# A change to a kernel

A Trainium2 kernel in Tile. Each change is traced through the code before it is run; then its result is given, and at the end why.

## The inputs

From the reference program:

~~~python
kernel_name = 'mk_conv_preact_d2_conv_nchw32_5b27bc'
~~~

The reference program's inputs, by name, type and shape:

~~~text
x: float32 [8, 32, 128, 128]
L0_conv_dct_w: float32 [256, 8, 1, 1]
L0_conv_w1: float32 [256, 256, 1, 1]
L0_conv_w2: float32 [256, 1, 3, 3]
L0_conv_w3: float32 [256, 256, 1, 1]
L0_conv_w4: float32 [256, 1, 3, 3]
L0_conv_w5: float32 [256, 256, 1, 1]
L0_conv_w6: float32 [256, 1, 3, 3]
L0_conv_inv_dct_w: float32 [256, 8, 1, 1]
L0_conv_agg_w: float32 [32, 256, 1, 1]
L1_conv_kernel: float32 [5, 5]
~~~

## The kernel

This version passes the check below. Parts that the changes do not touch are left out, as marked.

~~~python
from collections import deque
from contextlib import ExitStack
import concourse.bass as bass
import concourse.tile as tile
from concourse import mybir
from concourse._compat import with_exitstack
F32 = mybir.dt.float32
BF16 = mybir.dt.bfloat16
U32 = mybir.dt.uint32
AF = mybir.ActivationFunctionType
ALU = mybir.AluOpType
ORDERED = {mybir.EngineType.PE, mybir.EngineType.DVE, mybir.EngineType.Activation}
P = 128
C, K, H, W = 32, 8, 128, 128
CK = C * K
NO = 25
R = 8
NS = H // R
TW = 12
NT = 11
QW = TW + 4
HR = 38
HX = W + 4
SR = 6
EPS = 1e-5
C_ID = 2
C_B = 132
C_G = C_B + 152
C_G2 = C_G + 128
C_M32 = C_G2 + 32
C_M16 = C_M32 + 32
C_Q = C_M16 + 16
C_BASE = C_Q + 1
C_N = C_BASE + 4
# ... lines 35 to 51 left out
):
    nc = tc.nc
    NB = x.shape[0]
    const = ctx.enter_context(tc.tile_pool(name="const", bufs=1))
    keep = ctx.enter_context(tc.tile_pool(name="keep", bufs=1))
    xnp = ctx.enter_context(tc.tile_pool(name="xn", bufs=1))
    work = ctx.enter_context(tc.tile_pool(name="work", bufs=2))
    dram = ctx.enter_context(
        tc.tile_pool(name="dram", bufs=2, space=bass.MemoryType.DRAM)
    )
    ps_x = ctx.enter_context(
        tc.tile_pool(name="ps_x", bufs=5, space=bass.MemoryType.PSUM)
    )
    ps_d = ctx.enter_context(
        tc.tile_pool(name="ps_d", bufs=1, space=bass.MemoryType.PSUM)
    )
    def load_image(b, *engines):
        xn = xnp.tile([P, HR, HX], F32, name=f"xn_{b}", tag="xn")
        for rg in range(4):
            engine = engines[rg % len(engines)]
            s = slice(C * rg, C * (rg + 1))
            lo = 32 * rg - 3
            a, z = max(lo, 0), min(lo + HR, H)
            engine.dma_start(xn[s, a - lo : z - lo, 2 : 2 + W], x[b, :, a:z, :])
            for r in range(HR):
                y = lo + r
                if y < 0 or y >= H:
                    y = min(max(y, 0), H - 1)
                    engine.dma_start(
                        xn[s, r : r + 1, 2 : 2 + W], x[b, :, y : y + 1, :]
                    )
        return xn
    first = load_image(0, nc.scalar, nc.sync)
    cst = const.tile([P, C_N], F32, name="cst")
    nc.sync.dma_start(cst, consts)
    ident = cst[:, C_ID : C_ID + P]
    lw1 = const.tile([P, 2, CK], F32, name="lw1")
    lw3 = const.tile([P, 2, CK], F32, name="lw3")
    lw5 = const.tile([P, 2, CK], F32, name="lw5")
    ldct = const.tile([P, 2, 64], F32, name="ldct")
    lagg = const.tile([P, 2, C], F32, name="lagg")
    dwd = const.tile([P, 3, 2, 4, 3, C], F32, name="dwd")
    tb = [const.tile([P, 4, 4, W], F32, name=f"t{i}") for i in range(3)]
    tv = [const.tile([P, R + 2, W + 2], F32, name=f"tv{i}") for i in range(3)]
    for t in tv:
        nc.gpsimd.memset(t, 0.0)
    dwv = const.tile([P, 3, 9], F32, name="dwv")
    for n, w in enumerate((w2, w4, w6)):
        nc.sync.dma_start(dwv[:, n], w[P:CK].rearrange("p o a b -> p (o a b)"))
    band = const.tile([P, 5, P], F32, name="band")
    kb = const.tile([P, 25], F32, name="kb")
    ones = const.tile([C, P], F32, name="ones")
    nc.gpsimd.memset(ones, 1.0)
    neg = const.tile([P, 60], F32, name="neg")
    nc.vector.memset(neg, 0.0)
    nc.vector.tensor_copy(neg[:, 28:32], cst[:, C_B + 24 : C_B + 24 + P : 32])
    nplace = const.tile([P, 1], F32, name="nplace")
    nc.vector.tensor_scalar(nplace, cst[:, C_Q : C_Q + 1], -1.0, None, op0=ALU.mult)
    inner = const.tile([P, 2], F32, name="inner")
    for i in range(2):
        nc.vector.tensor_reduce(
            inner[:, i : i + 1],
            cst[:, C_M32 + 3 * i : C_M32 + C : 4],
            axis=mybir.AxisListType.X,
            op=ALU.add,
        )
    nc.vector.tensor_scalar(inner, inner, -1.0, 1.0, op0=ALU.mult, op1=ALU.add)
    with tc.tile_pool(name="setup", bufs=1) as sp:
        dwt = sp.tile([P, 3, 4, 9], F32, name="dwt")
        for n, w in enumerate((w2, w4, w6)):
# ... lines 122 to 127 left out
            for u in range(2):
                for dy in range(3):
                    s = slice(C * (u + dy), C * (u + dy + 1))
                    nc.gpsimd.tensor_tensor(
                        dwd[s, n, u],
                        cst[s, C_M32 : C_M32 + C]
                        .unsqueeze(1)
                        .unsqueeze(1)
                        .to_broadcast([C, 4, 3, C]),
                        dwt[s, n, :, 3 * dy : 3 * dy + 3].unsqueeze(3).to_broadcast([C, 4, 3, C]),
                        ALU.mult,
                    )
    xbp = ctx.enter_context(tc.tile_pool(name="xb", bufs=2))
    accp = ctx.enter_context(tc.tile_pool(name="acc", bufs=1))
    ps_dw = ctx.enter_context(
        tc.tile_pool(name="ps_dw", bufs=1, space=bass.MemoryType.PSUM)
    )
    dsum = keep.tile([P, R + 2, W + 2], F32, name="dsum")
    nc.gpsimd.memset(dsum, 0.0)
    held = set()
    xtd, xbd, idxd, x1d, stats = {}, {}, {}, {}, {}
    queues = {"D": deque(), "A": deque(), "P": deque(), "Q": deque()}
    PAIR = 1.95
    pairs = [0]
    now = [0]
    def push(task):
        want = next(task, None)
        if want:
            which, cost, *wait = want
            queues[which].append((cost, task, now[0] + (wait[0] if wait else 0)))
    def run(which, credit=1e9):
        q, took = queues[which], 0.0
        for _ in range(len(q) if which != "D" else 1000):
            i = next(
                (
                    i
                    for i, (c, _, at) in enumerate(q)
                    if at <= now[0] and (c != PAIR or pairs[0] < 2)
                ),
                None,
            )
            if i is None or took >= credit:
                break
            cost, task, _ = q[i]
            del q[i]
            took += cost
            pairs[0] += cost == PAIR
            push(task)
        if which == "Q":
            pairs[0] = 0
        return took
    def inverse_std(dst, var, tmp):
        nc.vector.tensor_scalar(tmp, var, EPS, None, op0=ALU.add)
        yield "A", 0
        nc.scalar.activation(tmp, tmp, AF.Sqrt)
        yield "D", 0.1
        nc.vector.reciprocal(dst, tmp)
    def group_stats(mv, name):
        lhsT = cst[:, C_G : C_G + P]
        mr = work.tile([P, 2], F32, name=f"mr_{name}", tag="mr")
        tmp = work.tile([P, 2], F32, name=f"tmp_{name}", tag="stmp")
        yield "P", 0
        pm = ps_x.tile([P, 512], F32, name=f"pm_{name}", tag="x")
        nc.tensor.matmul(pm[:, 0:1], lhsT, mv[:, 0:1], start=True, stop=True)
        nc.scalar.copy(mr[:, 0:1], pm[:, 0:1])
        yield "D", 0.3
        nc.vector.tensor_sub(tmp[:, 0:1], mv[:, 0:1], mr[:, 0:1])
# ... lines 195 to 198 left out
        pv = ps_x.tile([P, 512], F32, name=f"pv_{name}", tag="x")
# ... lines 200 to 204 left out
    def weights():
        natural, kc = {}, None
        for i, (name, w) in enumerate((("w1", w1), ("w3", w3), ("w5", w5))):
            t = accp.tile([P, 2, R * W // 2], F32, name=f"nat_{name}", tag=f"acc{i + 1}0")
# ... lines 209 to 212 left out
        kc = accp.tile([P, 2, R * W // 2], F32, name="w1_kc", tag="acc31")
# ... lines 214 to 219 left out
        for name, dst in (("w1", lw1), ("w3", lw3), ("w5", lw5)):
            for g in range(2):
                yield "P", 0
                ps = ps_x.tile([P, 512], F32, name=f"ps_{name}_{g}", tag="x")
# ... lines 224 to 230 left out
    def mixes():
        dq = work.tile([P, 2, K], F32, name="dq", tag="dq", bufs=1)
# ... lines 233 to 238 left out
        m8 = work.tile([P, 8], F32, name="m8", tag="m16", bufs=1)
        yield "D", 1.0, 10
        nc.vector.tensor_reduce(
            m8,
            cst[:, C_M32 : C_M32 + C].rearrange("p (a c) -> p c a", c=8),
            axis=mybir.AxisListType.X,
            op=ALU.add,
        )
        for m in range(2):
            nc.vector.tensor_tensor(
                ldct[:, m].rearrange("p (c i) -> p c i", i=K),
                m8.unsqueeze(2).to_broadcast([P, 8, K]),
                dq[:, m].unsqueeze(1).to_broadcast([P, 8, K]),
                ALU.mult,
            )
        iv = work.tile([P, 2, K], F32, name="iv", tag="iv", bufs=1)
        nc.sync.dma_start(iv, inv_w.rearrange("(m p) k a b -> p m (k a b)", p=P))
        ag = work.tile([C, CK], F32, name="ag", tag="xr")
        nc.sync.dma_start(ag, agg_w.rearrange("c i a b -> c (i a b)"))
        for m in range(2):
            yield "D", 0.5
            ib = work.tile([P, P], F32, name=f"ib_{m}", tag="xm")
            nc.vector.tensor_tensor(
                ib.rearrange("p (c k) -> p c k", k=K),
                cst[:, C_M16 : C_M16 + 16].unsqueeze(2).to_broadcast([P, 16, K]),
                iv[:, m].unsqueeze(1).to_broadcast([P, 16, K]),
                ALU.mult,
            )
            yield "P", 0
            ps = ps_x.tile([P, 512], F32, name=f"ps_ag_{m}", tag="x")[:, :C]
            nc.tensor.transpose(ps, ag[:, m * P : (m + 1) * P], ident[:C, :C])
            agt = work.tile([P, C], F32, name=f"agt_{m}", tag="agt")
            nc.scalar.copy(agt, ps)
            yield "P", 0
            ps2 = ps_x.tile([P, 512], F32, name=f"ps_ia_{m}", tag="x")[:, :C]
            nc.tensor.matmul(ps2, ib, agt, start=True, stop=True)
            nc.scalar.copy(lagg[:, m], ps2)
    def bands():
        nc.sync.dma_start(kb, k5.rearrange("a b -> (a b)").partition_broadcast(P))
        for dx in range(5):
            yield "D", 1.8
            nc.vector.tensor_scalar(
                band[:, dx], cst[:, 0:P], kb[:, dx : dx + 1], None, op0=ALU.mult
            )
            for i in range(1, 5):
                nc.vector.scalar_tensor_tensor(
                    band[:, dx],
                    cst[:, i : i + P],
                    kb[:, 5 * i + dx : 5 * i + dx + 1],
                    band[:, dx],
                    op0=ALU.mult,
                    op1=ALU.add,
                )
    def prep(b):
        xn = load_image(b, nc.gpsimd) if b else first
        yield "P", 0
        yield "D", 5.5
        st = work.tile([P, 8, 6], F32, name=f"st_{b}", tag="st")
        for i in range(8):
            nc.vector.bn_stats(
                st[:, i], xn[:, 3 + 4 * i : 7 + 4 * i, 2 : 2 + W]
            )
        mv = work.tile([P, 2], F32, name=f"mv_{b}", tag="mv")
        nc.vector.bn_aggr(mv, st.rearrange("p a b -> p (a b)"))
        yield "A", 0
        nc.scalar.copy(xn[:, :, 0:2], xn[:, :, 2:3].to_broadcast([P, HR, 2]))
        nc.scalar.copy(
            xn[:, :, 2 + W :], xn[:, :, 1 + W : 2 + W].to_broadcast([P, HR, 2])
        )
        mr = yield from group_stats(mv, f"a{b}")
        nc.vector.tensor_scalar(
            xn, xn, mr[:, 0:1], mr[:, 1:2], op0=ALU.subtract, op1=ALU.mult
        )
        push(sources(b, xn))
        idx = work.tile([P, 4, 8, K, 4], U32, name=f"idx_{b}", tag="idx", bufs=1)
        sq = dram.tile([NO // 2, 4, HR - 2, HX], F32, name=f"sq_{b}", tag="sq")
        for i in range((HR - 2) // SR):
            pd = ps_d.tile([P, SR // 2, HX], F32, name=f"pd_{b}_{i}", tag="pd")
            for aa in ((2, 4), (0, 0), (1, 1), (3, 2), (4, 3), (5, 5)):
                yield "D", PAIR
                push(squares(b, i, pd, xn, aa, sq, idx))
    def sources(b, xn):
        xl = dram.tile([H, W, C], F32, name=f"xl_{b}", tag="xl")
        for r in range(0, 32, 4):
            yield "P", 0
            pt = ps_x.tile([P, 4, P], F32, name=f"px_{b}_{r}", tag="x")
            for q in range(4):
                nc.tensor.transpose(pt[:, q], xn[:, 3 + r + q, 2 : 2 + W], ident)
            xs = work.tile([P, 4, P], F32, name=f"xs_{b}_{r}", tag="ct")
            nc.scalar.copy(xs, pt)
            for q in range(4):
                nc.gpsimd.dma_start(
                    xl.rearrange("(g r) x c -> r x g c", g=4)[r + q],
                    xs[:, q].rearrange("p (g c) -> p g c", c=C),
                )
        xt = xtd[b] = dram.tile([H, QW, NT, C], F32, name=f"xtd_{b}", tag="xtd")
        for j in range(QW):
            ta, tz = (1 if j < 2 else 0), (NT if j < 10 else NT - 1)
            xa = TW * ta + j - 2
            nc.gpsimd.dma_start(
                xt[:, j, ta:tz], xl[:, xa : xa + TW * (tz - ta - 1) + 1 : TW]
            )
        for ja, jz, t, at in ((0, 2, 0, 0), (10, QW, NT - 1, W - 1)):
            nc.gpsimd.dma_start(
                xt[:, ja:jz, t], xl[:, at : at + 1].to_broadcast([H, jz - ja, C])
            )
    def squares(b, i, pd, xn, aa, sq, idx):
        r0 = SR * i
        ds = []
        for e in range(2):
            o = 13 + 2 * aa[e] + e
            dy, dx = o // 5 - 2, o % 5 - 2
            ca, cz = max(0, -dx), min(HX, HX - dx)
            df = work.tile([P, SR, HX], F32, name=f"df_{b}_{i}_{o}", tag="df", bufs=4)
            nc.vector.tensor_sub(
                df[:, :, ca:cz],
                xn[:, r0 : r0 + SR, ca:cz],
                xn[:, r0 + dy : r0 + dy + SR, ca + dx : cz + dx],
            )
            ds.append((df, ca, cz))
        yield "A", 0
        for df, ca, cz in ds:
            nc.scalar.activation(df[:, :, ca:cz], df[:, :, ca:cz], AF.Square)
        yield "Q", 0
        for e in range(2):
            for h in range(2):
                df, ca, cz = ds[e]
                j = 2 * e + h
                nc.tensor.matmul(
                    pd[C * j : C * (j + 1), :, ca:cz],
                    neg[:, 28 - 4 * aa[e] : 60 - 4 * aa[e]],
                    df[:, SR // 2 * h : SR // 2 * (h + 1), ca:cz],
                    start=aa[0] == 2,
                    stop=aa[0] == 5,
                    skip_group_check=True,
                )
        if aa[0] < 5:
            return
        sm = work.tile([P, SR // 2, HX], F32, name=f"sm_{b}_{i}", tag="sm", bufs=1)
        nc.scalar.copy(sm, pd)
        for e in range(2):
            for h in range(2):
                j = 2 * e + h
                nc.gpsimd.dma_start(
                    sq[e::2, :, r0 + SR // 2 * h : r0 + SR // 2 * (h + 1)].rearrange(
                        "o g r x -> o g (r x)"
                    ),
                    sm[C * j : C * j + 24].rearrange("p r x -> p (r x)"),
                )
        q = {1: 0, 3: 1, 4: 2, 5: 3}.get(i)
        if q is not None:
            push(costs(b, q, sq, idx))
    def costs(b, i, sq, idx):
        yield "A", 0, 2
        while held:
            yield "A", 0, 1
        held.add(b)
        nc.gpsimd.dma_start(
            dsum[52:100, :, 1 : 1 + W],
# ... lines 398 to 407 left out
        v = work.tile([P, R, W + 2], F32, name=f"v_{b}_{i}", tag="v", bufs=1)
# ... lines 409 to 411 left out
        if i == 0:
            nc.vector.scalar_tensor_tensor(
                v[:, 0], dsum[:, 0], inner[:, 0:1], dsum[:, 1], op0=ALU.mult, op1=ALU.add
            )
        r1 = R - 1 if i == 3 else R
        nc.vector.tensor_add(v[:, :r1], v[:, :r1], dsum[:, 2 : 2 + r1])
        if i == 3:
            nc.vector.scalar_tensor_tensor(
                v[:, r1], dsum[:, R + 1], inner[:, 1:2], v[:, r1], op0=ALU.mult, op1=ALU.add
            )
        nc.vector.tensor_add(cost, v[:, :, 0:W], v[:, :, 1 : 1 + W])
        nc.vector.tensor_add(cost, cost, v[:, :, 2 : 2 + W])
        for h in range(0, R, 4):
            yield "P", 0
            pt = ps_x.tile([P, 4, P], F32, name=f"pt_{b}_{i}_{h}", tag="x")
            for q in range(4):
                nc.tensor.transpose(pt[:, q], cost[:, h + q], ident)
            if h:
                held.clear()
            ct = work.tile([P, 4, P], F32, name=f"ct_{b}_{i}_{h}", tag="ct")
            nc.scalar.copy(ct[:, :, 0 : 4 * NO], pt[:, :, 0 : 4 * NO])
            mx = work.tile([P, 16, K], F32, name=f"mx_{b}_{i}_{h}", tag="mx")
            for q in range(4):
                yield "D", 1.85
                y = 8 * i + h + q
                for rg in range(4):
                    c25 = ct[:, q, rg : rg + 4 * NO - 3 : 4]
                    nc.vector.max(mx[:, 4 * q + rg], c25)
                    nc.vector.max_index(
                        idx[:, rg, y // 4, :, y % 4], mx[:, 4 * q + rg], c25
                    )
        push(places(b, idx, i))
    def places(b, idx, i):
        if i == 0:
            idxd[b] = dram.tile([4, 8, K * 4, W], BF16, name=f"idxd_{b}", tag="idxd")
        yield "D", 2.6
        oc = work.tile([P, R, W + 2], F32, name=f"oc_{b}_{i}", tag="v", bufs=1)
        oc = oc.rearrange("p r w -> p (r w)")
        o, ct = oc[:, 0:256], oc[:, 256:512]
        nc.vector.tensor_copy(
            o.rearrange("p (g z) -> p g z", g=4),
            idx[:, :, 2 * i : 2 * i + 2].rearrange("p g s k y -> p g (s k y)"),
        )
        nc.vector.tensor_scalar(ct, o, 5.0, None, op0=ALU.is_ge)
        for lim in (10.0, 15.0, 20.0):
            nc.vector.scalar_tensor_tensor(ct, o, lim, ct, op0=ALU.is_ge, op1=ALU.add)
        nc.vector.scalar_tensor_tensor(o, ct, float(QW - 5), o, op0=ALU.mult, op1=ALU.add)
        o3 = o.rearrange("p (s y) -> p s y", y=4)
        nc.vector.tensor_tensor(
            o3,
            o3,
            cst[:, C_BASE : C_BASE + 4].unsqueeze(1).to_broadcast([P, 64, 4]),
            ALU.add,
        )
        yield "P", 0
        for h in range(2):
            pt = ps_x.tile([P, 512], F32, name=f"pi_{b}_{i}_{h}", tag="x")
            nc.tensor.transpose(pt[:, :P], o[:, h * P : (h + 1) * P], ident)
            li = work.tile([P, P], BF16, name=f"li_{b}_{i}_{h}", tag="li")
            nc.scalar.copy(li, pt[:, :P])
            nc.gpsimd.dma_start(
                idxd[b][2 * h : 2 * h + 2, 2 * i : 2 * i + 2].rearrange("g s k x -> g (s k) x"),
                li,
            )
        ready.add((b, i))
        if i == 3:
            ready.add(b)
    ready = set()
    xbs, xts, ibs, selss = {}, {}, {}, {}
    def gather_load(b, s4, g):
        if g == 0:
            xt = xts[b, s4] = work.tile([P, NT, C], F32, name=f"xt_{b}_{s4}", tag="xt", bufs=3)
            ys = [min(max(4 * s4 - 2 + r, 0), H - 1) for r in range(8)]
            if ys[7] - ys[0] == 7:
                nc.gpsimd.dma_start(
                    xt.rearrange("p t c -> p (t c)"),
                    xtd[b][ys[0] : ys[0] + 8].rearrange("r x t c -> (r x) (t c)"),
                )
            else:
                for r, y in enumerate(ys):
                    nc.gpsimd.dma_start(
                        xt[QW * r : QW * (r + 1)].rearrange("p t c -> p (t c)"),
                        xtd[b][y].rearrange("x t c -> x (t c)"),
                    )
        for k2 in range(2):
            ib = work.tile(
                [P, 2, 4, W], BF16, name=f"ib_{b}_{s4}_{g}_{k2}", tag="ib", bufs=5
            )
            k0 = 4 * g + 2 * k2
            nc.gpsimd.dma_start(
                ib.rearrange("p k y x -> p (k y x)"),
                idxd[b][s4 // 8, s4 % 8, 4 * k0 : 4 * k0 + 8]
                .rearrange("k x -> (k x)")
                .partition_broadcast(P),
            )
            ibs[b, s4, g, k2] = ib
    def gather_select(b, s4, g, k2=(0, 1)):
        for k2 in k2:
            sel = work.tile(
                [P, 2, 4, W], F32, name=f"sel_{b}_{s4}_{g}_{k2}", tag="sel", bufs=4
            )
            ib = ibs.pop((b, s4, g, k2))
            nc.scalar.activation(ib, ib, AF.Square, bias=nplace)
            nc.scalar.activation(sel, ib, AF.Relu, scale=-1.0, bias=1.0)
            selss[b, s4, g, k2] = sel
    def gather_pixels(b, s4, g):
        n, h = s4 // 2, s4 % 2
        if h == 0 and g == 0:
            xbs[b, n] = xbp.tile([P, 2, R, W], F32, name=f"xb_{b}_{n}", tag="xb")
        xb, xt = xbs[b, n], xts[b, s4]
        sels = [selss.pop((b, s4, g, k2)) for k2 in range(2)]
        pg = ps_x.tile([P, 4, W], F32, name=f"pg_{b}_{s4}_{g}", tag="x")
        for t in range(NT):
            xa, xz = TW * t, min(TW * (t + 1), W)
            for j in range(4):
                nc.tensor.matmul(
                    pg[C * j : C * (j + 1), :, xa:xz],
                    xt[:, t],
                    sels[j // 2][:, j % 2, :, xa:xz],
                    start=True,
                    stop=True,
                )
        nc.scalar.copy(xb[:, g, 4 * h : 4 * h + 4], pg)
        if h == 1 and g == 1:
            nc.gpsimd.dma_start(xbd[b][:, :, R * n : R * (n + 1)], xb)
    def rows_before_t(i, b, n):
        t = tb[i - 1]
        if n < NS:
            nc.sync.dma_start(t[0:64, :, 0], t[64:P, :, 3])
        else:
            nc.gpsimd.memset(t[0:64, :, 0], 0.0)
    def rows_before_v(i, b, n):
        v = tv[i - 1]
        if n < NS:
            nc.sync.dma_start(v[:, 0:2], v[:, R : R + 2])
        else:
            nc.gpsimd.memset(v[:, 0 : i + 1], 0.0)
    def pointwise_v(i, b, n, lhsT, src):
        v = tv[i - 1]
        if n == NS:
            nc.gpsimd.memset(v[:, i + 1 : 6], 0.0)
        r0, r1 = (i - 1 if n == 0 else 0), (R if n < NS else i - 1)
        for h in range(0, r1, 4):
            hr = min(4, r1 - h)
            ps = ps_x.tile([P, 4, W], F32, name=f"pv{i}_{b}_{n}_{h}", tag="x")
            for g in range(2):
                nc.tensor.matmul(
                    ps[:, :hr],
                    lhsT[:, g, P:CK],
# ... lines 561 to 564 left out
            a = max(h, r0)
            nc.scalar.copy(v[:, 2 + a : 2 + h + hr, 1 : 1 + W], ps[:, a - h : hr])
    def pointwise_t(i, b, n, lhsT, src):
        t = tb[i - 1]
        nb = 2 if n < NS else 1
        nr = 4 if n < NS else i - 1
        if n == NS and i == 1:
            nc.gpsimd.memset(t[:, :, 2], 0.0)
        else:
            for q in range(2):
                ps = ps_x.tile([P, 2, 2, W], F32, name=f"p{i}_{b}_{n}_{q}", tag="x")
                for e in range(2):
                    s = slice(C * (2 * q + e), C * (2 * q + e + 1))
                    for g in range(2):
                        rows = src(g)
                        for r in range(nr):
                            nc.tensor.matmul(
                                ps[C * r : C * (r + 1), e, :nb],
                                lhsT[:, g, s],
                                rows[:, r : r + 4 * nb - 3 : 4],
                                start=g == 0,
                                stop=g == 1,
                            )
                nc.scalar.copy(
                    t[: C * nr, 2 * q : 2 * q + 2, 2 : 2 + nb], ps[: C * nr, :, :nb]
                )
            for r in range(i - 1) if n == 0 else range(i - 1, 4) if n == NS else ():
                nc.gpsimd.memset(t[C * r : C * (r + 1), :, 2], 0.0)
        nc.sync.dma_start(t[64:P, :, 0:nb], t[0:64, :, 2 : 2 + nb])
        if nb == 2:
            nc.sync.dma_start(t[0:64, :, 1], t[64:P, :, 2])
    def depthwise_v(i, b, n):
        v = tv[i - 1]
        nr = R if n < NS else i
        out_ = accp.tile([P, R, W], F32, name=f"acc{i}_{b}_{n}_1", tag=f"acc{i}1")
        acc = out_[:, :nr]
        for k, (dy, dx) in enumerate(
            ((1, 1), (0, 0), (0, 1), (0, 2), (1, 0), (1, 2), (2, 0), (2, 1), (2, 2))
        ):
            tap = dwv[:, i - 1, 3 * dy + dx : 3 * dy + dx + 1]
            rows = v[:, dy : dy + nr, dx : dx + W]
            if k == 0:
                nc.scalar.activation(acc, rows, AF.Copy, scale=tap)
                yield out_
            else:
                nc.vector.scalar_tensor_tensor(
                    acc, rows, tap, acc, op0=ALU.mult, op1=ALU.add
                )
        yield
# ... lines 614 to 616 left out
    def depthwise_t(i, b, n):
        t = tb[i - 1].rearrange("p q (h k) w -> p q h k w", k=2)
        nb = 2 if n < NS else 1
        pt = [
            ps_dw.tile([P, 2, 2, W], F32, name=f"pw{i}_{b}_{n}_{u}", tag=f"dw{u}")
# ... lines 622 to 624 left out
        parts = ((1, 2), (0, 1)) if i != 2 and n < NS else ((0, 2),)
# ... lines 626 to 640 left out
        acc = accp.tile([P, R, W], F32, name=f"acc{i}_{b}_{n}_0", tag=f"acc{i}0")
        rows = acc.rearrange("p (k e) w -> p e k w", e=4)
# ... lines 643 to 649 left out
    def final_load(b, n):
# ... lines 651 to 654 left out
        xr = work.tile([P, 2 * W], F32, name=f"xr_{b}_{n}", tag="xr")
        xr = xr[:, : nr * nw].rearrange("p (r w) -> p r w", w=nw)
# ... lines 657 to 662 left out
        xf = xbp.tile([P, 2, R, W], F32, name=f"xf_{b}_{n}", tag="xf", bufs=1)
# ... lines 664 to 672 left out
    def final_dct(b, n, acc, xf, j0, j1):
        for r0 in range(0, R, 4):
            a, z = max(r0, j0), min(r0 + 4, j1)
            if a >= z:
                continue
            pc = [
                ps_x.tile([P, 4, W], F32, name=f"pc_{b}_{n}_{m}_{r0}", tag="x") for m in range(2)
            ]
            for h in range(2):
                for m in range(2):
                    o = 64 * ((h + m + 1) % 2)
                    nc.tensor.matmul(
                        pc[m][o : o + 64, : z - a],
                        ldct[64 * h : 64 * h + 64, m],
                        xf[64 * h : 64 * h + 64, m, a:z],
                        start=True,
                        stop=True,
                    )
            for m in range(2):
                nc.vector.tensor_mul(acc[m][:, a:z], acc[m][:, a:z], pc[m][:, : z - a])
    def final_add(b, n, acc, xr, j0, j1):
        ya = R * n - 3 + j0
        whole = j1 - j0 == R
        nr, nw = (2, W) if whole else (j1 - j0, C)
        pa = ps_x.tile([P, 512], F32, name=f"pa_{b}_{n}", tag="x")
        pa = pa[:, : nr * nw].rearrange("p (r w) -> p r w", w=nw)
        for m in range(2):
            for j in range(4):
                ra = 2 * j if whole else j0
                xa = 0 if whole else C * j
                nc.tensor.matmul(
                    pa[C * j : C * (j + 1)],
                    lagg[:, m],
                    acc[m][:, ra : ra + nr, xa : xa + nw],
                    start=m == 0,
                    stop=m == 1,
                )
        yield
        nc.vector.tensor_add(xr, xr, pa)
        nc.vector.bn_stats(stats[b][:, n], xr)
        for j in range(4):
            ra = ya + 2 * j if whole else ya
            xa = 0 if whole else C * j
            nc.gpsimd.dma_start(
                x1d[b][:, ra : ra + nr, xa : xa + nw], xr[C * j : C * (j + 1)]
            )
    def layer1(b):
        yield "D", 0.2
        mv = work.tile([P, 2], F32, name=f"mv1_{b}", tag="mv1")
        nc.vector.bn_aggr(mv, stats[b].rearrange("p a b -> p (a b)"))
        mr = yield from group_stats(mv, f"b{b}")
        dg = work.tile([C, 2, C], F32, name=f"dg_{b}", tag="dg")
# ... lines 725 to 729 left out
        pb = ps_x.tile([P, 512], F32, name=f"pb_{b}", tag="x")
# ... lines 731 to 733 left out
        bc = work.tile([P, 2, C], F32, name=f"bc_{b}", tag="bc")
        nc.scalar.copy(bc.rearrange("p a b -> p (a b)"), pb[:, : 2 * C])
        last = b == NB - 1
        if last:
            ends = xnp.tile([P, HR, HX], F32, name="ends", tag="xn")
# ... lines 739 to 741 left out
        def load(c):
            if last:
                m = work.tile([P, 2, 4, W], F32, name=f"xo_{c}", tag="sel", bufs=4)
                t = [ends[:, c // 4], ends[:, c // 4 + 1], m[:, 0], m[:, 1]]
            else:
                t = [
                    work.tile([P, 4, W], F32, name=f"{name}_{b}_{c}_{e}", tag=name)
# ... lines 749 to 758 left out
        def normalise(c):
            t = xys[c]
            for e in range(2):
                for i in range(4):
                    nc.vector.tensor_scalar(
                        t[3 - 2 * e][:, i],
                        t[e][:, i],
                        bc[:, 0, c + 4 * e + i : c + 4 * e + i + 1],
                        bc[:, 1, c + 4 * e + i : c + 4 * e + i + 1],
                        op0=ALU.subtract,
                        op1=ALU.mult,
                    )
        for c in range(0, C if last else 8, 8):
            load(c)
        push(middle(b, mr))
        for c in range(0, C, 8):
# ... lines 775 to 778 left out
            ps = [
                ps_x.tile([P, 4, W], F32, name=f"p5_{b}_{c}_{e}", tag="x") for e in range(2)
            ]
            t = xys.pop(c)
            for k, dx in enumerate((0, -2, -1, 1, 2)):
                xa, xz = max(0, -dx), min(W, W - dx)
                for h in range(2):
                    for e in range(2):
                        r, o = 64 * h, 64 * ((h + e) % 2)
                        nc.tensor.matmul(
                            ps[e][o : o + 64, :, xa:xz],
                            band[r : r + 64, dx + 2, r : r + 64],
                            t[3 - 2 * e][r : r + 64, :, xa + dx : xz + dx],
                            start=k == 0,
                            stop=k == 4,
                        )
            yield "D", 3.6 if last else 1.6
            if last and c + 8 < C:
                normalise(c + 8)
            for e in range(2):
                y = t[2 * e]
                nc.vector.tensor_add(y, y, ps[e])
                for a, z in ((0, 62), (66, P)):
# ... lines 802 to 804 left out
                    )
            if c + 8 < C and not last:
                yield "A", 0, 1
                load(c + 8)
        done.add((b, 0))
    def middle(b, mr):
        df = work.tile([P, SR, HX], F32, name=f"mid_{b}", tag="mid", bufs=1)
# ... lines 812 to 820 left out
        nc.vector.tensor_scalar(
# ... lines 822 to 825 left out
            op0=ALU.subtract,
            op1=ALU.mult,
        )
        for dy in range(5):
            if dy in (2, 4):
                yield "D", 2.0
            for dx in range(5):
                nc.vector.scalar_tensor_tensor(
# ... lines 834 to 836 left out
                    acc,
                    op0=ALU.mult,
                    op1=ALU.add,
                )
        for r in range(4):
            nc.gpsimd.dma_start(out[b, :, 62 + r], acc[C * r : C * (r + 1)])
        done.add((b, 1))
    done = set()
    steps = [(b, n) for b in range(NB) for n in range(NS + 1)]
    units = [
        (b, 2 * n + h, g) if n < NS else None
        for b, n in steps
        for h in range(2)
        for g in range(2)
    ]
    lws, funcs = (lw1, lw3, lw5), (AF.Relu, AF.Relu, AF.Sigmoid)
    accs, fins = {}, {}
    def unit(stage, u, *rest):
        if 0 <= u < len(units) and units[u]:
            if stage is gather_load:
                at = (units[u][0], units[u][1] % 8 // 2)
                until(lambda: at in ready, 4.0)
            stage(*units[u], *rest)
    def source(i, b, n):
        src = xbs.pop((b, n), None) if i == 1 else accs.pop((i - 1, b, n))
        return (lambda g: src[:, g]) if i == 1 else (lambda g: src[g])
    def end(b, n, xr, j0, j1):
        yield from final_add(b, n, accs.pop((3, b, n)), xr, j0, j1)
        if n == NS:
            push(layer1(b))
    total = 5.5 + 3.3 + 36 * 1.95 + 4 * 4.6 + 32 * 1.85 + 4 * 2.6 + 4 * 3.6 + 6.6
    owed = [0.0]
    def tick(b, i):
        now[0] += 1
        owed[0] += total / (NS - 2 if b else NS - 6) * (0.4 if i == 0 else 0.2)
        owed[0] -= run("D", owed[0]) if owed[0] > 0 else 0
        owed[0] = min(owed[0], 6.0)
    def turn(credit):
        now[0] += 1
        run("D", credit)
        run("A")
        run("P")
        run("Q")
    def until(cond, credit):
        while not cond():
            turn(credit)
    with tc.manual_schedule(engines=ORDERED):
# ... lines 884 to 886 left out
        xbd[0] = dram.tile([P, 2, H, W], F32, name="xbd_0", tag="xbd")
        for i in range(3):
            nc.gpsimd.memset(tb[i][0:64, :, 0], 0.0)
        for u in range(7):
            unit(gather_load, u)
            for _ in range({2: 3, 3: 1}.get(u, 0)):
                turn(4.0)
            unit(gather_select, u - 2)
            unit(gather_pixels, u - 3)
        u = 4
        dt = dv = kept = iter(())
        later = iter(())
        for s in range(len(steps) + 2):
            if s < len(steps):
                b, n = steps[s]
                if s == 2:
                    push(bands())
                if n == (0 if b else 4) and b + 1 < NB:
                    until(lambda: b in ready, 4.0)
                    push(prep(b + 1))
                if n == NS - 1 and b + 1 < NB:
                    until(lambda: b + 1 in ready, 4.0)
                    xbd[b + 1] = dram.tile([P, 2, H, W], F32, name=f"xbd_{b+1}", tag="xbd")
            for i in (3, 2, 1, 0):
# ... lines 911 to 913 left out
                if live:
                    bi, ni = steps[si]
                if live and i:
                    src = source(i, bi, ni)
                    pointwise_v(i, bi, ni, lws[i - 1], src)
                    new_v, new_t = depthwise_v(i, bi, ni), depthwise_t(i, bi, ni)
                    accs[i, bi, ni] = [None, next(new_v)]
                next(later, None)
                if live and not i:
                    if ni == 0:
                        x1d[bi] = dram.tile([C, H, W], F32, name=f"x1d_{bi}", tag="x1d")
                        stats[bi] = work.tile([P, NS + 1, 6], F32, name=f"stat_{bi}", tag="stat")
                    xr, xf, j0, j1 = fins.pop(si)
                run("P")
                if live and not i:
                    final_dct(bi, ni, accs[3, bi, ni], xf, j0, j1)
                run("Q")
                if s < len(steps):
                    unit(gather_select, u + 1, (0,))
                    unit(gather_load, u + 3)
                    tick(b, i)
                next(later, None)
                next(new_v, None)
                if live and i:
                    pointwise_t(i, bi, ni, lws[i - 1], src)
                next(kept, None)
                if s < len(steps):
                    unit(gather_pixels, u)
                next(dt, None)
                run("A")
                next(dv, None)
                if s < len(steps):
                    unit(gather_select, u + 1, (1,))
                    u += 1
                next(dt, None)
                kept, dv, dt = dv, new_v, new_t
                if live and not i:
                    later = end(bi, ni, xr, j0, j1)
                if not i and 0 <= s - 1 < len(steps):
                    fins[s - 1] = final_load(*steps[s - 1])
        next(kept, None)
        for _ in later:
            pass
        until(lambda: {(NB - 1, 0), (NB - 1, 1)} <= done, 4.0)
_INS = [
    "x",
# ... lines 960 to 970 left out
def _constants():
# ... lines 972 to 976 left out
    pair = (p % 32) // 2
    c[:, C_G : C_G + P] = (pair[:, None] == pair[None, :]) / 8.0
    c[:C, C_G2 : C_G2 + C] = (pair[:C, None] == pair[None, :C]) / 2.0
    c[p, C_M32 + p % 32] = 1.0
    c[p, C_M16 + p // 8] = 1.0
    c[:, C_Q] = p
    c[:, C_BASE : C_BASE + 4] = (p % TW)[:, None] + QW * np.arange(4)[None, :]
    return c
def kernel(**inputs):
# ... lines 986 to 994 left out
    for name, a in given.items():
        a = _np.ascontiguousarray(a)
        arrays[f"in_{name}_dram"] = a
        args.append(
            nc.dram_tensor(
# ... lines 1000 to 1003 left out
    args.append(
        nc.dram_tensor("out_0_dram", shape, _mybir.dt.float32, kind="ExternalOutput").ap()
# ... lines 1006 to 1011 left out
~~~

## The check

Each version is built for the chip and then run in the instruction-level simulator with its race detector on. The run must end, and the outputs must be finite and agree with the reference within bounds. A version can fail by a data race, a semaphore race, a deadlock, NaN or inf, wrong values, a read of memory that it has not written, or a refusal by the build. The simulator fills memory that was never written with NaN and refuses most reads of bytes that still belong to an earlier tile. Tile gives a tile its slot at its first write; tiles of one tag take their slots in the order in which the code first writes them, while other ready work may be reordered; a deadlock over slots is found when the kernel is built.

## Change 1, to the kernel above

~~~diff
--- before.py
+++ after.py
@@ -16,13 +16,15 @@
 NO = 25
 R = 8
 NS = H // R
-TW = 12
-NT = 11
+TW = 11
+NT = 12
+HW = W // 2
 QW = TW + 4
 HR = 38
 HX = W + 4
 SR = 6
 EPS = 1e-5
+NP = 3
 C_ID = 2
 C_B = 132
 C_G = C_B + 152
@@ -105,8 +107,22 @@
     neg = const.tile([P, 60], F32, name="neg")
     nc.vector.memset(neg, 0.0)
     nc.vector.tensor_copy(neg[:, 28:32], cst[:, C_B + 24 : C_B + 24 + P : 32])
-    nplace = const.tile([P, 1], F32, name="nplace")
-    nc.vector.tensor_scalar(nplace, cst[:, C_Q : C_Q + 1], -1.0, None, op0=ALU.mult)
+    place = cst[:, C_Q : C_Q + 1]
+    ident_b = const.tile([P, P], BF16, name="ident_b")
+    nc.vector.tensor_copy(ident_b, ident)
+    half = const.tile([P, 1], F32, name="half")
+    base = const.tile([P, 4], F32, name="base")
+    nc.vector.tensor_scalar(half, place, float(HW), None, op0=ALU.is_ge)
+    nc.vector.scalar_tensor_tensor(
+        base,
+        half.to_broadcast([P, 4]),
+        -float(HW % TW),
+        cst[:, C_BASE : C_BASE + 4],
+        op0=ALU.mult,
+        op1=ALU.add,
+    )
+    nc.vector.tensor_scalar(half, base[:, 0:1], 0.0, float(TW), op0=ALU.is_lt, op1=ALU.mult)
+    nc.vector.tensor_scalar(base, base, half, None, op0=ALU.add)
     inner = const.tile([P, 2], F32, name="inner")
     for i in range(2):
         nc.vector.tensor_reduce(
@@ -318,30 +334,52 @@
                 yield "D", PAIR
                 push(squares(b, i, pd, xn, aa, sq, idx))
     def sources(b, xn):
-        xl = dram.tile([H, W, C], F32, name=f"xl_{b}", tag="xl")
+        xl = dram.tile([H, W, NP * C], BF16, name=f"xl_{b}", tag="xl")
         for r in range(0, 32, 4):
-            yield "P", 0
-            pt = ps_x.tile([P, 4, P], F32, name=f"px_{b}_{r}", tag="x")
-            for q in range(4):
-                nc.tensor.transpose(pt[:, q], xn[:, 3 + r + q, 2 : 2 + W], ident)
-            xs = work.tile([P, 4, P], F32, name=f"xs_{b}_{r}", tag="ct")
-            nc.scalar.copy(xs, pt)
-            for q in range(4):
+            rows = xn[:, 3 + r : 7 + r, 2 : 2 + W]
+            yield "A", 0
+            parts = [
+                work.tile([P, 4, W], BF16, name=f"part{s}_{b}_{r}", tag=f"part{s}", bufs=1)
+                for s in range(NP)
+            ]
+            rest = work.tile([P, 4, W], F32, name=f"rest_{b}_{r}", tag="rest", bufs=1)
+            nc.scalar.copy(parts[0], rows)
+            yield "D", 0.7
+            nc.vector.tensor_sub(rest, rows, parts[0])
+            yield "A", 0
+            nc.scalar.copy(parts[1], rest)
+            yield "D", 0.7
+            nc.vector.tensor_sub(parts[2], rest, parts[1])
+            for q0 in (0, 2):
+                yield "P", 0
+                pt = ps_x.tile([P, 2, 4, NP, C], BF16, name=f"px_{b}_{r}_{q0}", tag="x")
+                for q in range(2):
+                    for s in range(NP):
+                        nc.tensor.transpose(pt[:, q, :, s], parts[s][:, q0 + q], ident_b)
+                xs = work.tile([P, 2, 4, NP * C], BF16, name=f"xs_{b}_{r}_{q0}", tag="ct")
+                nc.scalar.copy(xs, pt.rearrange("p q g s c -> p q g (s c)"))
+                for q in range(2):
+                    nc.gpsimd.dma_start(
+                        xl.rearrange("(g r) x e -> r x g e", g=4)[r + q0 + q], xs[:, q]
+                    )
+        xt = xtd[b] = dram.tile([H, QW, NT, NP * C], BF16, name=f"xtd_{b}", tag="xtd")
+        for j in range(QW):
+            for f in range(2):
+                ta, tz = f * (NT // 2), (f + 1) * (NT // 2)
+                if j < 2 and f == 0:
+                    ta += 1
+                if HW * f + TW * (NT // 2 - 1) + j - 2 >= W:
+                    tz -= 1
+                xa = HW * f + TW * (ta - f * (NT // 2)) + j - 2
                 nc.gpsimd.dma_start(
-                    xl.rearrange("(g r) x c -> r x g c", g=4)[r + q],
-                    xs[:, q].rearrange("p (g c) -> p g c", c=C),
-                )
-        xt = xtd[b] = dram.tile([H, QW, NT, C], F32, name=f"xtd_{b}", tag="xtd")
-        for j in range(QW):
-            ta, tz = (1 if j < 2 else 0), (NT if j < 10 else NT - 1)
-            xa = TW * ta + j - 2
+                    xt[:, j, ta:tz], xl[:, xa : xa + TW * (tz - ta - 1) + 1 : TW]
+                )
+        jz = W + 2 - HW - TW * (NT // 2 - 1)
+        for ja, jz, t, at in ((0, 2, 0, 0), (jz, QW, NT - 1, W - 1)):
             nc.gpsimd.dma_start(
-                xt[:, j, ta:tz], xl[:, xa : xa + TW * (tz - ta - 1) + 1 : TW]
-            )
-        for ja, jz, t, at in ((0, 2, 0, 0), (10, QW, NT - 1, W - 1)):
-            nc.gpsimd.dma_start(
-                xt[:, ja:jz, t], xl[:, at : at + 1].to_broadcast([H, jz - ja, C])
-            )
+                xt[:, ja:jz, t], xl[:, at : at + 1].to_broadcast([H, jz - ja, NP * C])
+            )
+        sourced.add(b)
     def squares(b, i, pd, xn, aa, sq, idx):
         r0 = SR * i
         ds = []
@@ -443,7 +481,7 @@
         push(places(b, idx, i))
     def places(b, idx, i):
         if i == 0:
-            idxd[b] = dram.tile([4, 8, K * 4, W], BF16, name=f"idxd_{b}", tag="idxd")
+            idxd[b] = dram.tile([4, 8, 2, K * 4, HW], BF16, name=f"idxd_{b}", tag="idxd")
         yield "D", 2.6
         oc = work.tile([P, R, W + 2], F32, name=f"oc_{b}_{i}", tag="v", bufs=1)
         oc = oc.rearrange("p r w -> p (r w)")
@@ -460,7 +498,7 @@
         nc.vector.tensor_tensor(
             o3,
             o3,
-            cst[:, C_BASE : C_BASE + 4].unsqueeze(1).to_broadcast([P, 64, 4]),
+            base.unsqueeze(1).to_broadcast([P, 64, 4]),
             ALU.add,
         )
         yield "P", 0
@@ -469,22 +507,25 @@
             nc.tensor.transpose(pt[:, :P], o[:, h * P : (h + 1) * P], ident)
             li = work.tile([P, P], BF16, name=f"li_{b}_{i}_{h}", tag="li")
             nc.scalar.copy(li, pt[:, :P])
-            nc.gpsimd.dma_start(
-                idxd[b][2 * h : 2 * h + 2, 2 * i : 2 * i + 2].rearrange("g s k x -> g (s k) x"),
-                li,
-            )
+            for f in range(2):
+                nc.gpsimd.dma_start(
+                    idxd[b][i, 4 * h : 4 * h + 4, f],
+                    li[:, HW * f : HW * (f + 1)],
+                )
         ready.add((b, i))
         if i == 3:
             ready.add(b)
-    ready = set()
-    xbs, xts, ibs, selss = {}, {}, {}, {}
-    def gather_load(b, s4, g):
-        if g == 0:
-            xt = xts[b, s4] = work.tile([P, NT, C], F32, name=f"xt_{b}_{s4}", tag="xt", bufs=3)
+    ready, sourced = set(), set()
+    xbs, xts, ibs = {}, {}, {}
+    def gather_load(b, s4, f):
+        if f == 0:
+            xt = xts[b, s4] = work.tile(
+                [P, NT, NP * C], BF16, name=f"xt_{b}_{s4}", tag="xt", bufs=3
+            )
             ys = [min(max(4 * s4 - 2 + r, 0), H - 1) for r in range(8)]
             if ys[7] - ys[0] == 7:
                 nc.gpsimd.dma_start(
-                    xt.rearrange("p t c -> p (t c)"),
+                    xt[: 8 * QW].rearrange("p t c -> p (t c)"),
                     xtd[b][ys[0] : ys[0] + 8].rearrange("r x t c -> (r x) (t c)"),
                 )
             else:
@@ -493,46 +534,36 @@
                         xt[QW * r : QW * (r + 1)].rearrange("p t c -> p (t c)"),
                         xtd[b][y].rearrange("x t c -> x (t c)"),
                     )
-        for k2 in range(2):
-            ib = work.tile(
-                [P, 2, 4, W], BF16, name=f"ib_{b}_{s4}_{g}_{k2}", tag="ib", bufs=5
-            )
-            k0 = 4 * g + 2 * k2
-            nc.gpsimd.dma_start(
-                ib.rearrange("p k y x -> p (k y x)"),
-                idxd[b][s4 // 8, s4 % 8, 4 * k0 : 4 * k0 + 8]
-                .rearrange("k x -> (k x)")
-                .partition_broadcast(P),
-            )
-            ibs[b, s4, g, k2] = ib
-    def gather_select(b, s4, g, k2=(0, 1)):
-        for k2 in k2:
-            sel = work.tile(
-                [P, 2, 4, W], F32, name=f"sel_{b}_{s4}_{g}_{k2}", tag="sel", bufs=4
-            )
-            ib = ibs.pop((b, s4, g, k2))
-            nc.scalar.activation(ib, ib, AF.Square, bias=nplace)
-            nc.scalar.activation(sel, ib, AF.Relu, scale=-1.0, bias=1.0)
-            selss[b, s4, g, k2] = sel
-    def gather_pixels(b, s4, g):
+        ib = work.tile([P, K, 4, HW], BF16, name=f"ib_{b}_{s4}_{f}", tag="sel", bufs=4)
+        nc.gpsimd.dma_start(
+            ib.rearrange("p k y x -> p (k y x)"),
+            idxd[b][s4 % 8 // 2, s4 // 8 * 2 + s4 % 2, f].rearrange("k x -> (k x)").partition_broadcast(P),
+        )
+        ibs[b, s4, f] = ib
+    def gather_select(b, s4, f):
+        ib = ibs[b, s4, f]
+        nc.vector.tensor_scalar(ib, ib, place, None, op0=ALU.is_equal)
+    def gather_pixels(b, s4, f):
         n, h = s4 // 2, s4 % 2
-        if h == 0 and g == 0:
+        if h == 0 and f == 0:
             xbs[b, n] = xbp.tile([P, 2, R, W], F32, name=f"xb_{b}_{n}", tag="xb")
         xb, xt = xbs[b, n], xts[b, s4]
-        sels = [selss.pop((b, s4, g, k2)) for k2 in range(2)]
-        pg = ps_x.tile([P, 4, W], F32, name=f"pg_{b}_{s4}_{g}", tag="x")
-        for t in range(NT):
-            xa, xz = TW * t, min(TW * (t + 1), W)
-            for j in range(4):
-                nc.tensor.matmul(
-                    pg[C * j : C * (j + 1), :, xa:xz],
-                    xt[:, t],
-                    sels[j // 2][:, j % 2, :, xa:xz],
-                    start=True,
-                    stop=True,
-                )
-        nc.scalar.copy(xb[:, g, 4 * h : 4 * h + 4], pg)
-        if h == 1 and g == 1:
+        sel = ibs.pop((b, s4, f))
+        pg = ps_x.tile([P, 2, 4, HW], F32, name=f"pg_{b}_{s4}_{f}", tag="x")
+        for t in range(NT // 2):
+            xa, xz = TW * t, min(TW * (t + 1), HW)
+            for s in range(NP):
+                for j in range(4):
+                    nc.tensor.matmul(
+                        pg[C * j : C * (j + 1), :, :, xa:xz],
+                        xt[: 8 * QW, f * (NT // 2) + t, C * s : C * (s + 1)],
+                        sel[: 8 * QW, j : j + 5 : 4, :, xa:xz],
+                        start=s == 0,
+                        stop=s == NP - 1,
+                        skip_group_check=True,
+                    )
+        nc.scalar.copy(xb[:, :, 4 * h : 4 * h + 4, HW * f : HW * (f + 1)], pg)
+        if h == 1 and f == 1:
             nc.gpsimd.dma_start(xbd[b][:, :, R * n : R * (n + 1)], xb)
     def rows_before_t(i, b, n):
         t = tb[i - 1]
@@ -844,10 +875,10 @@
     done = set()
     steps = [(b, n) for b in range(NB) for n in range(NS + 1)]
     units = [
-        (b, 2 * n + h, g) if n < NS else None
+        (b, 2 * n + h, f) if n < NS else None
         for b, n in steps
         for h in range(2)
-        for g in range(2)
+        for f in range(2)
     ]
     lws, funcs = (lw1, lw3, lw5), (AF.Relu, AF.Relu, AF.Sigmoid)
     accs, fins = {}, {}
@@ -855,7 +886,7 @@
         if 0 <= u < len(units) and units[u]:
             if stage is gather_load:
                 at = (units[u][0], units[u][1] % 8 // 2)
-                until(lambda: at in ready, 4.0)
+                until(lambda: at in ready and at[0] in sourced, 4.0)
             stage(*units[u], *rest)
     def source(i, b, n):
         src = xbs.pop((b, n), None) if i == 1 else accs.pop((i - 1, b, n))
@@ -864,7 +895,7 @@
         yield from final_add(b, n, accs.pop((3, b, n)), xr, j0, j1)
         if n == NS:
             push(layer1(b))
-    total = 5.5 + 3.3 + 36 * 1.95 + 4 * 4.6 + 32 * 1.85 + 4 * 2.6 + 4 * 3.6 + 6.6
+    total = 5.5 + 3.3 + 8 * 1.4 + 36 * 1.95 + 4 * 4.6 + 32 * 1.85 + 4 * 2.6 + 4 * 3.6 + 6.6
     owed = [0.0]
     def tick(b, i):
         now[0] += 1
@@ -929,7 +960,7 @@
                     final_dct(bi, ni, accs[3, bi, ni], xf, j0, j1)
                 run("Q")
                 if s < len(steps):
-                    unit(gather_select, u + 1, (0,))
+                    unit(gather_select, u + 1)
                     unit(gather_load, u + 3)
                     tick(b, i)
                 next(later, None)
@@ -943,7 +974,6 @@
                 run("A")
                 next(dv, None)
                 if s < len(steps):
-                    unit(gather_select, u + 1, (1,))
                     u += 1
                 next(dt, None)
                 kept, dv, dt = dv, new_v, new_t
~~~

### Trace

1. Hunks in order.
 - Constants: `TW = 11`, `NT = 12`, `HW = 64`, `NP = 3`, so `QW = 15`.
 - Setup: `place`, `ident_b` (bf16), `half` and `base` replace `nplace`.
 - `sources`: three bf16 parts, tiles `part0..2` and `rest` (bufs=1), bf16 transposes into tag `x`, `xs` in tag `ct`, wider `xl` and `xtd`, new set `sourced`.
 - `places`: `idxd` becomes `[4, 8, 2, 32, 64]`, and `base` replaces the constant column.
 - Gather: a unit is now an image half `f`. `ib` takes tag `sel`, the comparison is in place on VectorE, and the matmuls are bf16 over 120 partitions.
 - Main loop: one select per unit, and `until` also waits for `sourced`.

2. Base column. `C_BASE` holds `p % TW + QW*y`. For x >= 64, `-float(HW % TW)` subtracts 9.
 - x=64: 64%11=9, giving 0.
 - x=66: 0-9=-9, so `is_lt` times 11 adds 11 and gives 2.
 - x=127: 6-9+11=8, and (127-64)%11=8.
 - x=10 stays 10.
 `half` is read before its rewrite and rewritten before the final add, in trace order, with Tile supplying the waits. The arithmetic holds.

3. Range of the place. The `places` code yields 15*dy+dx plus base, with a maximum of 15*(4+3)+4+10=119. This is below 120 and exact in bf16. All patch rows lie in `8 * QW` = 120 partitions.

4. Is all of `xtd` written? For f=0, t=0 is skipped for j=0,1, and the tuple `(0, 2, 0, 0)` fills it.
 - f=1: the test is 64+55+j-2 >= 128, true from j=11, where t=11 is skipped.
 - `jz` = 130-64-55 = 11, so the second tuple fills j=11..14 of t=11.
 - Middle trip j=5, f=1: xa=67, stop 67+55+1=123, six columns 67..122.
 - Last trip j=14, f=1: xa=76, five columns up to 120.
 The pixel at (j,t) is half base + 11t + j - 2, matching step 2. There are no gaps.

5. Index layout. `li` rows for h are (g,s,k,y), g in 2h..2h+1, 32 rows per (g,s). `idxd[b][i, 4*h : 4*h+4, f]` therefore puts (g,s) at 2g+s. The reader takes `s4 % 8 // 2` for i and `s4 // 8 * 2 + s4 % 2`. For s4=13: i=2, row 3, which is g=1, s=1. That is right, and `at in ready` names the same i. A [4,32,64] destination meets a [128,64] source, as many elements in the same order.

6. Select and products. `ib` is broadcast to all 128 partitions, compared with fp32 `place`, and becomes 0 or 1. `sel[:120, j:j+5:4]` gives k=j and j+4, the old k=4g+j for g=0,1. `pg` is [2,4,64] fp32 = 2048 bytes, one bank. The last t has xa=55, xz=64. Only `xt[:120]` is read, and the two load paths fill exactly those rows.

7. Do the start flags break sums? For fixed t and quadrant j, s=0 starts and s=1,2 follow before the next t. The next start clears bits of that bank and quadrant, but the Trainium skill's PSUM page says it clears bits and not data. Each finished column range is never accumulated again. Correct. Three bf16 parts carry about 24 mantissa bits, and multiplication by 1 keeps them, so values stay near fp32.

8. bf16 transposes: `pt` is 2*4*3*32*2 = 1536 bytes. `pt[:, q, :, s]` has runs of 32 elements at 64-byte offsets. The PSUM page requires even runs starting on 4 bytes for paired writes, and that holds. Input, identity and output are all bf16. The output view is [P,4,32] against a 2-D input; element counts agree, and no printed line shows a refusal. ScalarE reads bf16 from PSUM legally. Columns emerge as (g, s, c), as `xl` expects.

9. Space. Gone: `ib` 5*2048. New: `xt` +2688, parts 3072, `rest` 2048, constants a few hundred. `sel` stays 4096 per slot, also with `xo_`. The sum falls. PSUM stays 5+1+2 banks.

10. Slots of `sel`. At a main-loop trip, load u+3 comes before pixels u, so live tiles are u, u+1, u+2, u+3: four of four. In the prologue, load u sees u-3..u. The slot for load 7 comes from unit 3, whose matmuls are in the prologue's last trip. `xt`: load of unit 8 at u=5 needs s4 2,3,4, three of three. In the last image, `xo_` tiles follow all gathers.

11. `sources` now lives longer. Could `xn` be overwritten, or `xtd` be read early? Gather loads wait for `at[0] in sourced`, and `prep(b+1)` is pushed only after loads of b have passed that test. The new set closes the early read of `xtd`; `xn` is not overwritten in any case, since Tile releases a tile only after all its accessors.

12. Slots of `ct` (bufs=2): `xs` shares with the `ct` of `costs`, which is held over four later `yield "D", 1.85`. Formerly `sources` took about 8 turns, now about 32, overlapping `costs`. Could an ACT copy of `xs` need a slot freed only by later VectorE work?
 - Approximate turns in the prologue: `sources` uses P at turns 2,3,6,7,10,11,14,15. The twelfth pair is in turn 6, so costs 0 starts in turn 8 and its first `ct` is in turn 11. Its four reads fall in turns 12-15, and the h=4 tile is at turn 15.
 - One `ct` and one `xs` at a time fit two slots, since `xs` is freed by its own DMAs.
 - Costs 1 is pushed after pair 24, near turn 13. It starts at 16 and makes its tile at 19, when costs 0 has at most one read left at the front of the D queue. `sources` has P at 18 and 19.

13. Later hand-overs: `held` clears at h=4, and the next `costs` needs an A and a D turn. Once the pairs are used up, a credit near 4 runs two or three reads per turn, so the older tile is free or has one read left in the next D phase. Such a read needs only a `ct` already written, so a short wait does not form a cycle. The queue contents from `weights`, `mixes`, `costs` and `layer1` are partly left out, so this timing is approximate. It is the riskiest spot.

14. `part` and `rest` tiles, bufs=1: one generator writes and consumes them in order, and the next r starts after both transposes. There is no cycle. Distinct engines get waits from Tile.

15. Weighing: indexing, coverage, flags and operand rules close. No certain fault was found. The riskiest new access is the copy into `xs` in tag `ct`, closed only by the queue timing of steps 12 and 13, where a failure would be a slot deadlock. The forecast is a pass with that reservation.

Verdict before the run: it passes the check (chance of passing: 66 in 100).

### Result

The version deadlocked.

~~~text
DeadlockException: Deadlock detected!
Tile xn_3_26016 (needed by I-26017, InstDMACopy from kernel.py::77) is waiting for a slot of tag 'xn' of pool 'xn' (bufs=1); all of that tag's slots are held by xn_2_13631.
Tile xs_2_20_0_21334 (needed by I-21335, InstTensorCopy from kernel.py::360) is waiting for a slot of tag 'ct' of pool 'work' (bufs=2); all of that tag's slots are held by ct_2_1_4_20355, ct_2_2_0_21124.
Tile pv2_1_9_4_21491 (needed by I-21492, InstMatmult from kernel.py::589) is waiting for a slot of tag 'x' of pool 'ps_x' (bufs=5); all of that tag's slots are held by p3_1_8_0_21373, p3_1_8_1_21391, pg_1_22_0_21413, pv2_1_9_0_21487, px_2_20_0_21327.
Tile ib_1_24_1_21714 (needed by I-21715, InstDMACopy from kernel.py::538) is waiting for a slot of tag 'sel' of pool 'work' (bufs=4); all of that tag's slots are held by ib_1_22_1_20960, ib_1_23_0_21146, ib_1_23_1_21343, ib_1_24_0_21511.
Tile xt_1_25_21901 (needed by I-21902, InstDMACopy from kernel.py::527) is waiting for a slot of tag 'xt' of pool 'work' (bufs=3); all of that tag's slots are held by xt_1_22_20740, xt_1_23_21144, xt_1_24_21509.
Tile xf_1_9_22057 (needed by I-22058, InstDMACopy from kernel.py::700) is waiting for a slot of tag 'xf' of pool 'xb' (bufs=1); all of that tag's slots are held by xf_1_8_21299.
Tile xr_1_10_22850 (needed by I-22851, InstDMACopy from kernel.py::691) is waiting for a slot of tag 'xr' of pool 'work' (bufs=2); all of that tag's slots are held by xr_1_8_21294, xr_1_9_22052.
If the tiles on a line above must be live at the same time, raise bufs= for their tag or give some of them another tag.
  line 1037, in kernel: with _tile.TileContext(nc) as tc:
~~~

## Trying a fix

The ScalarE copy into `xs_2_20_0` waits for a `ct` slot; both are held by `ct_2_1_4` and `ct_2_2_0`. Steps 12 and 13 raise this hazard but close it by approximate timing. In `costs`, each `ct` is read in four later `yield "D", 1.85` segments. The change stretches `sources` to sixteen `xs` tiles per image, so r=20, q0=0 falls while two `costs` tasks still owe reads. The ordered ScalarE queue stops at the copy; later VectorE reads likely sit behind work needing that queue. `px_2_20_0` stays held, and the `x`, `sel`, `xt`, `xf`, `xr` and `xn` lines likely follow. The line at fault is the `xs` tile with `tag="ct"`. `xs` needs a slot independent of `costs`; a third `ct` slot would still depend on timing and cost 2048 bytes.

~~~diff
--- before.py
+++ after.py
@@ -357,5 +357,7 @@
                     for s in range(NP):
                         nc.tensor.transpose(pt[:, q, :, s], parts[s][:, q0 + q], ident_b)
-                xs = work.tile([P, 2, 4, NP * C], BF16, name=f"xs_{b}_{r}_{q0}", tag="ct")
+                xs = work.tile(
+                    [P, 2, 4, NP * C], BF16, name=f"xs_{b}_{r}_{q0}", tag="xs", bufs=1
+                )
                 nc.scalar.copy(xs, pt.rearrange("p q g s c -> p q g (s c)"))
                 for q in range(2):
~~~

An `xs` slot is now freed by the two DMAs traced directly after its copy, needing no VectorE read. `costs` keeps both `ct` slots. The new tag takes 1536 bytes per partition; the change freed 10240 and added about 8130, so the total stays below the original. The remaining risk is another timing-dependent tag, such as `v`, shared by `costs` and `places`, or a numerical fault that the build stop hid. A pass is more likely than not. Chance of passing: 79 in 100.

The patched version passed the check.

The run confirms that the build finds no slot deadlock and the outputs pass; the patched version was not run on a chip. The patch cures the fault and keeps all that the change set out to do. With `bufs=1` it gives up one overlap: each `xs` copy waits for both DMAs of the one before. What the reads wait behind on VectorE, marked likely, remains a partial guess; the run does not show it.

## Why change 1 failed

The rule is from the code: `manual_schedule(engines=ORDERED)` keeps PE, VectorE and ScalarE in written order, so a copy waiting for a slot stops all later work on its engine. If, for every slot of its tag, a read that frees the slot stands behind an operation that needs that later work, the wait never ends. Before the change `sources` had eight P turns and no D turn, and so should be done before `costs` begins.

On a chip. The build stops while the instructions are being ordered, so no program exists and nothing reaches a chip.

The trace in hindsight. Steps 12 and 13 reached the right tag and closed it wrongly. Step 13 says "Such a read needs only a `ct` already written, so a short wait does not form a cycle." That ignores the read's place on an in-order VectorE: whatever is written before it must finish first, and some of that needs ScalarE, for example the depthwise taps after `nc.scalar.activation(acc, rows, AF.Copy, scale=tap)`.

Step 12 counted prologue turns only, where `turn(4.0)` sets the credit. Step 13's "credit near 4" fits `tick` only for b=0 and i above 0. `total` is 199.2, so for b=1, where the build stopped, one tick adds 199.2/14*0.2, about 2.8, or about 5.7 at i=0. That is often only a few entries, shared in queue order between `prep`, `sources` and `costs`, so four reads can take several ticks.

Step 13 also noted that `held` clears at h=4. Two `ct` tiles from successive `costs` can then be live together, leaving none for `xs`, and the step took that overlap to be short. Those lines are all printed.

To carry over. When a change stretches a generator that borrows another generator's tag, count the live tiles in the steady loop with its own credit. If all slots can be held, check what precedes the freeing reads on their in-order engine before calling the wait short.
